# A change to a kernel

A Trainium2 kernel in raw Bass. Each change is traced through the code before it is run; then its result is given, and at the end why.

## The inputs

From the reference program:

~~~python
kernel_name = 'mk_cond_seq_d2_seqx_r2_9f001e'
~~~

The reference program's inputs, by name, type and shape:

~~~text
x: float32 [8, 512, 512]
cond_1024: float32 [8, 512]
mask_BxSxSx11_ik0: int32 [8, 512, 512, 11]
L0_cond_W_self: float32 [512, 1024]
L0_cond_b_self: float32 [512]
L0_cond_w_bias: float32 [11]
L0_cond_b_bias: float32 []
L0_cond_Wq: float32 [2, 512, 512]
L0_cond_bq: float32 [2, 512]
L0_cond_Wk: float32 [2, 512, 512]
L0_cond_bk: float32 [2, 512]
L0_cond_Wout: float32 [2, 16, 32, 512]
L0_cond_bout: float32 [2, 512]
L1_cond_ln_g: float32 [512]
L1_cond_ln_b: float32 [512]
L1_cond_Wg: float32 [512, 512]
L1_cond_bg: float32 [512]
L1_cond_Wb: float32 [512, 512]
L1_cond_bb: float32 [512]
L1_cond_Wqkv: float32 [1536, 512]
L1_cond_bqkv: float32 [1536]
L1_cond_Wp: float32 [512, 512]
L1_cond_bp: float32 [512]
L1_cond_W1: float32 [2048, 512]
L1_cond_b1: float32 [2048]
L1_cond_W2: float32 [512, 2048]
L1_cond_b2: float32 [512]
~~~

## The kernel

This version passes the check below. Parts that the changes do not touch are left out, as marked.

~~~python
from contextlib import ExitStack
import concourse.bass as bass
from concourse import mybir
F32 = mybir.dt.float32
F32R = mybir.dt.float32r
I32 = mybir.dt.int32
ALU = mybir.AluOpType
ACT = mybir.ActivationFunctionType
AX = mybir.AxisListType.X
P = 128
B, N, D = 8, 512, 512
H = 16
DH = D // H
L = 11
NK = 20
MP = 32
FC = D // P
NT = N // P
HC = P // DH
HK = H * NK
CK = HC * NK
NEG = -9000000000000000.0
EPS = 1e-5
ds = bass.ds
def sems(nc, ctx, names):
    return {n: ctx.enter_context(nc.semaphore(n)) for n in names.split()}
# ... lines 27 to 30 left out
def prologue(nc, t, d):
    with ExitStack() as ctx:
        def sb(name, shape, dt=F32):
            return ctx.enter_context(nc.sbuf_tensor(name, shape, dt))
# ... lines 35 to 48 left out
        ones64 = sb("ones64", [P, 64])
# ... lines 50 to 55 left out
        bank = ctx.enter_context(nc.psum_tensor("p_bank", [P, 8, 512], F32))
# ... lines 57 to 62 left out
        def _(sp):
            sp.wait_ge(s["zeroed"], 1)
            sp.dma_start(cond64[:, :, :], d["cond64"]).then_inc(s["cond_in"], 16)
            sp.dma_start(wself_raw[:, :, :], d["wself_t"].rearrange("(c p) o -> p c o", p=P)).then_inc(s["ld_wself"], 16)
            for c in range(FC):
                sp.dma_start(x20[:, c, :].rearrange("p (b m) -> p b m", b=B)[:, :, 0:NK],
                             d["x_t"][:, :, c, 0:NK].rearrange("b p m -> p b m")).then_inc(s["ld_x20"], 16)
            sp.dma_start(hot20[:, :], d["hot20"]).then_inc(s["ld_hot"], 16)
            sp.dma_start(wk[:, :, :, :], d["wk_t"].rearrange("e (c p) o -> p e c o", p=P)).then_inc(s["ld_wk"], 16)
            sp.dma_start(wq[:, :, :, :], d["wq"].rearrange("e (c p) o -> p e c o", p=P)).then_inc(s["ld_wq"], 16)
            sp.dma_start(wout[:, :, :, :], d["wout_t"].rearrange("e (c p) o -> p e c o", p=P)).then_inc(s["ld_wout"], 16)
            sp.dma_start(wg[:, :, :], d["wg_t"].rearrange("(c p) o -> p c o", p=P)).then_inc(s["ld_gb"], 16)
            sp.dma_start(wb[:, :, :], d["wb_t"].rearrange("(c p) o -> p c o", p=P)).then_inc(s["ld_gb"], 16)
            for e in range(2):
                for g in range(2):
                    sp.wait_ge(s["v_done"], 2 * e + g + 1)
                    for part in range(2):
                        sp.dma_start(d["v_rows"][part, e, g * P:(g + 1) * P, :],
                                     vparts[:, g, part, :].bitcast(F32)).then_inc(s["st_v"], 16)
                for f in range(FC):
                    i = FC * e + f
                    sp.wait_ge(s["m_done_dve"], FC * (i + 1))
                    sp.wait_ge(s["m_done_act"], FC * (i + 1))
                    sp.dma_start(d["m_rows"][:, :, f, e, :].rearrange("b p k -> p b k"),
                                 mout[:, i % 2, :, :]).then_inc((s["st_m0"], s["st_m1"])[i % 2], 16)
            sp.wait_ge(s["gb_step"], 6)
            sp.dma_start(d["gb_rows"][:, 0, :], gs8[:, :]).then_inc(s["st_gb"], 16)
            sp.dma_start(d["gb_rows"][:, 1, :], bs8[:, :]).then_inc(s["st_gb"], 16)
            sp.wait_ge(s["st_gb"], 32)
            sp.wait_ge(s["st_v"], 16 * 8)
            sp.wait_ge(s["st_m0"], 16 * FC)
            sp.wait_ge(s["st_m1"], 16 * FC)
        @block.gpsimd
        def _(pool):
            nc.gpsimd.memset(x20[:, :, :], 0.0).then_inc(s["zeroed"], 1)
            nc.gpsimd.memset(ones64[:, :], 1.0).then_inc(s["zeroed"], 1)
            nc.gpsimd.memset(kdiag[:, :, :, :], 0.0).then_inc(s["zeroed"], 1)
            pool.wait_ge(s["w1_hi"], 1)
            nc.gpsimd.tensor_tensor(t["w1l"][:, :, :], wself_raw[:, 0:FC, :], t["w1h"][:, :, :].bitcast(F32),
                                    ALU.subtract).then_inc(s["w1_split"], 1)
        @block.scalar
        def _(act):
            act.dma_start(bq64[:, :, :, :], d["bq64"]).then_inc(s["bq_in"], 16)
            act.dma_start(t["bself"][:, :], d["b_self"]).then_inc(s["ld_const"], 16)
            act.dma_start(bout2[:, :, :], d["bout"]).then_inc(s["ld_const"], 16)
            act.dma_start(t["ident"][:, :], d["ident"]).then_inc(s["ld_const"], 16)
            act.dma_start(t["hot"][:, :], d["hot"]).then_inc(s["ld_const"], 16)
            act.dma_start(t["wbias"][:, :], d["w_bias"].partition_broadcast(P)).then_inc(s["ld_const"], 16)
            act.dma_start(t["bbias"][:, :], d["b_bias"].partition_broadcast(P)).then_inc(s["ld_const"], 16)
            act.dma_start(bk[:, :, :], d["bk"]).then_inc(s["ld_small"], 16)
            for row, src in ((bg8, d["bg"]), (bb8, d["bb"]), (lng8, d["ln_g"]), (lnb8, d["ln_b"])):
                act.dma_start(row[:, :], src.partition_broadcast(B)).then_inc(s["ld_small"], 16)
            act.wait_ge(s["ld_const"], 16 * 6)
            for o in range(FC):
                act.wait_ge(s["sf_ready"], o + 1)
                nc.scalar.activation(sf20[:, o, :], bank[:, 4 + o, 0:B * MP], ACT.Identity,
                                     bias=t["bself"][:, o:o + 1]).then_inc(s["sf_done"], 1)
            for i in range(2 * FC):
                if i >= 2:
                    act.wait_ge((s["st_m0"], s["st_m1"])[i % 2], 16 * (i // 2))
                for h in range(FC):
                    act.wait_ge(s["m_ready"], 2 * (FC * i + h) + 2)
                    nc.scalar.activation(mout[:, i % 2, 4:8, h * CK:(h + 1) * CK],
                                         bank[:, 2 * (h % 2) + 1, 0:4 * CK].rearrange("p (b k) -> p b k", b=4),
                                         ACT.Copy).then_inc(s["m_done_act"], 1)
# ... lines 128 to 130 left out
            nc.vector.tensor_copy(t["sq"][:, :], bank[0:64, 0, :]).then_inc(s["sq_hi"], 1)
            dve.wait_ge(s["sq_hi"], 1)
            nc.vector.tensor_tensor(t["sq"][32:64, :], bank[32:64, 0, :], t["sq"][32:64, :].bitcast(F32),
                                    ALU.subtract).then_inc(s["sq_split"], 1)
# ... lines 135 to 210 left out
                nc.tensor.matmul(out, t["sq"][:, o * P:(o + 1) * P], z20[:, :], start=True, stop=False)
# ... lines 212 to 266 left out
def graph(nc, t, d):
    with ExitStack() as ctx:
        def sb(name, shape, dt=F32):
            return ctx.enter_context(nc.sbuf_tensor(name, shape, dt))
        xraw = sb("xraw", [P, FC, N])
        xh, xl = sb("xh", [P, FC, N], F32R), sb("xl", [P, FC, N], F32R)
        xn = sb("xn", [P, NT, D])
        adj = sb("adj", [P, NT * 2 * NK, L], I32)
        adjw = sb("adjw", [P, NT * 2 * NK, L])
        cnt, vb, mask, blocked, cadd = (sb(n, [P, NT, 2, NK]) for n in ("cnt", "vb", "mask", "blocked", "cadd"))
        m = sb("m", [P, FC, 2, HK])
        vdiag = sb("vdiag", [CK, 2, 2, FC, P], F32R)
        z = sb("z", [64, N], F32R)
        sf = sb("sf", [P, FC, N])
        ot = sb("ot", [P, FC, N])
        e = sb("e", [P, NT, 2, H, NK])
        mx, sm, rc = (sb(n, [P, NT, 2 * H]) for n in ("mx", "sm", "rc"))
        wth, wtl = sb("wth", [CK, 2, N], F32R), sb("wtl", [CK, 2, N], F32R)
        st = sb("st", [P, NT, 6])
        mv = sb("mv", [P, NT, 2])
        ve, rstd, mhalf = sb("ve", [P, NT]), sb("rstd", [P, NT]), sb("mhalf", [P, NT])
        ln = sb("ln", [P, NT, D])
        hout = sb("hout", [P, FC, N])
        gcol, bcol = sb("gcol", [P, FC, B]), sb("bcol", [P, FC, B])
        onesr = sb("onesr", [64, P], F32R)
        ones64 = sb("g_ones64", [P, 64])
        bank = ctx.enter_context(nc.psum_tensor("g_bank", [P, 8, 512], F32))
        s = sems(nc, ctx, "x_t_in x_in adj_in m_in v_in gb_in set_up xh_done xl_done rs_ready z_done sf_ready "
                          "sf_done adj_step sc_ready mult_done add_done mx_done sub_done exp_done sum_done "
                          "rc_done w_done wtr_ready wh_done wl_done att_mm att_done back_ready h_done "
                          "st_done mv_done ve_done rstd_done ln_done lnt_ready lnt_done h_stored t_stored")
        block = ctx.enter_context(nc.Block())
        def heads(x):
            return x.unsqueeze(2).broadcast_to([P, 2, H, NK])
        def keys(x):
            return x.unsqueeze(2).broadcast_to([P, 2 * H, NK])
        @block.sync
        def _(sp):
# ... lines 305 to 309 left out
            def load_first(b):
                sp.dma_start(xraw[:, :, :], d["x_t"][ds(b, 1)].rearrange("o p c n -> (o p) c n")).then_inc(s["x_t_in"], 16)
            def load_adj(b):
                sp.dma_start(adj[:, :, :], d["adj"][ds(b, 1)].rearrange("o p k l -> (o p) k l")).then_inc(s["adj_in"], 16)
            def load_m(b):
                sp.dma_start(m[:, :, :, :], d["m_rows"][ds(b, 1)].rearrange("o p c e k -> (o p) c e k")).then_inc(s["m_in"], 16)
            def load_v(b):
                for part in range(2):
                    for dr in range(2):
                        for j in range(HC):
                            sp.dma_start(
                                vdiag[NK * j:NK * j + NK, part, dr, :, DH * j:DH * j + DH].bitcast(F32),
                                d["v_rows"][part, dr, ds(b * MP, NK), :].rearrange(
                                    "m (c j g) -> m c j g", c=FC, j=HC)[:, :, j, :]).then_inc(s["v_in"], 16)
            def load_x(b):
                sp.dma_start(xn[:, :, :], d["x"][ds(b, 1)].rearrange("o (t p) f -> (o p) t f", p=P)).then_inc(s["x_in"], 16)
            def stores(b, at):
                sp.wait_ge(s["h_done"], at[0])
                sp.dma_start(d["h_rows"][ds(b, 1)].rearrange("o p t f -> (o p) t f"), xn[:, :, :]).then_inc(s["h_stored"], 16)
                sp.wait_ge(s["lnt_done"], at[0])
                sp.dma_start(d["t_rows"][ds(b, 1)].rearrange("o p c n -> (o p) c n"), hout[:, :, :]).then_inc(s["t_stored"], 16)
            load_first(0)
            load_adj(0)
            load_m(0)
            load_v(0)
            load_x(0)
            def step(b):
                const = isinstance(b, int)
                four, one16, eight = (b * k if const else sp.snap(b * k) for k in (4, 16, 8))
                prev = b - 1 if const else sp.snap(b - 1)
                sp.wait_ge(s["rs_ready"], b)
                sp.wait_ge(s["xl_done"], b)
                load_first(b)
                sp.wait_ge(s["adj_step"], 6 * b)
                load_adj(b)
                sp.wait_ge(s["sc_ready"], four)
                load_m(b)
                sp.wait_ge(s["att_mm"], eight)
                load_v(b)
                stores(prev, (four,))
                sp.wait_ge(s["h_stored"], one16)
                sp.wait_ge(s["ln_done"], four)
                load_x(b)
            step(1)
            with sp.Fori(2, B) as b:
                step(b)
            stores(B - 1, (4 * B,))
            sp.wait_ge(s["h_stored"], 16 * B)
            sp.wait_ge(s["t_stored"], 16 * B)
        @block.gpsimd
        def _(pool):
            nc.gpsimd.memset(vdiag[:, :, :, :, :].bitcast(F32), 0.0).then_inc(s["set_up"], 1)
            nc.gpsimd.memset(onesr[:, :].bitcast(F32), 1.0).then_inc(s["set_up"], 1)
            nc.gpsimd.memset(ones64[:, :], 1.0).then_inc(s["set_up"], 1)
            nc.gpsimd.memset(mhalf[:, :], -0.5).then_inc(s["set_up"], 1)
            def front(b):
                pool.wait_ge(s["xh_done"], b + 1)
                pool.wait_ge(s["sf_ready"], 4 * b)
                nc.gpsimd.tensor_tensor(xl[:, :, :], xraw[:, :, :], xh[:, :, :].bitcast(F32),
                                        ALU.subtract).then_inc(s["xl_done"], 1)
            def softmax(b):
                for i in range(NT + 2):
                    if i < NT:
                        pool.wait_ge(s["mult_done"], 4 * b + i + 1)
                        nc.gpsimd.tensor_tensor(e[:, i], e[:, i], heads(cadd[:, i]), ALU.add).then_inc(s["add_done"], 1)
                    if i >= 2:
                        pool.wait_ge(s["rc_done"], 4 * b + i - 1)
                        pool.wait_ge(s["exp_done"], 4 * b + i - 1)
                        v = e[:, i - 2].rearrange("p e h k -> p (e h) k")
                        nc.gpsimd.tensor_tensor(v, v, keys(rc[:, i - 2]), ALU.mult).then_inc(s["w_done"], 1)
            def back(b):
                pool.wait_ge(s["ve_done"], 2 * b + 2)
                nc.gpsimd.tensor_tensor(rstd[:, :], ve[:, :], mhalf[:, :], ALU.pow).then_inc(s["rstd_done"], 1)
            pool.wait_ge(s["set_up"], 4)
            front(0)
            softmax(0)
            def step(b):
                front(b)
                back(b - 1)
                softmax(b)
            step(1)
            with pool.Fori(2, B) as b:
                step(b)
            back(B - 1)
        @block.scalar
        def _(act):
            act.wait_ge(s["gb_in"], 16 * 2 * FC)
            def self_features(b):
                for o in range(FC):
                    act.wait_ge(s["sf_ready"], 4 * b + o + 1)
                    act.wait_ge(s["att_done"], 4 * b)
                    nc.scalar.activation(sf[:, o, :], bank[:, (o + 1) % 2, :], ACT.Identity,
                                         bias=t["bself"][:, o:o + 1]).then_inc(s["sf_done"], 1)
            def exps(b):
                for i in range(NT):
                    act.wait_ge(s["sub_done"], 4 * b + i + 1)
                    nc.scalar.activation(e[:, i], e[:, i], ACT.Exp).then_inc(s["exp_done"], 1)
            def weights_t(b):
                for i in range(2 * FC):
                    act.wait_ge(s["wtr_ready"], 8 * b + i + 1)
                    act.wait_ge(s["att_mm"], 8 * b + max(i - 1, 0))
                    nc.scalar.activation(wth[:, i % 2, :], bank[0:CK, 6 + i % 2, :], ACT.Copy).then_inc(s["wh_done"], 1)
            def scale_ln(b, prev16):
                act.wait_ge(s["t_stored"], prev16)
                for f in range(FC):
                    act.wait_ge(s["lnt_ready"], 4 * b + f + 1)
                    nc.scalar.activation(hout[:, f, :], bank[:, 6 + f % 2, :], ACT.Identity,
                                         bias=bcol[:, f, ds(b, 1)], scale=gcol[:, f, ds(b, 1)]).then_inc(s["lnt_done"], 1)
            self_features(0)
            exps(0)
            def step(b):
                weights_t(b - 1)
                self_features(b)
                scale_ln(b - 1, 16 * b - 16)
                exps(b)
            step(1)
            with act.Fori(2, B) as b:
                step(b)
            weights_t(B - 1)
            scale_ln(B - 1, 16 * B - 16)
        @block.vector
        def _(dve):
            def front(b):
                dve.wait_ge(s["x_t_in"], 16 * b + 16)
                dve.wait_ge(s["sf_ready"], 4 * b)
                nc.vector.tensor_copy(xh[:, :, :], xraw[:, :, :]).then_inc(s["xh_done"], 1)
            def nonzero_rows(b):
                dve.wait_ge(s["rs_ready"], b + 1)
                dve.wait_ge(s["sf_ready"], 4 * b)
                nc.vector.tensor_scalar(z[:, :], bank[0:64, 0, :], 0.0, t["hot"][:, ds(b, 1)],
                                        ALU.not_equal, ALU.mult).then_inc(s["z_done"], 1)
            def labels(b):
                dve.wait_ge(s["adj_in"], 16 * b + 16)
                dve.wait_ge(s["w_done"], 4 * b)
                flat = "p t e k -> p (t e k)"
                wl = t["wbias"][:, :].unsqueeze(1).broadcast_to([P, NT * 2 * NK, L])
                nc.vector.tensor_tensor(adjw[:, :, :], adj[:, :, :], wl, ALU.mult).then_inc(s["adj_step"], 1)
                nc.vector.tensor_reduce(cnt[:].rearrange(flat), adj[:, :, :], AX, ALU.add).then_inc(s["adj_step"], 1)
                dve.wait_ge(s["adj_step"], 6 * b + 1)
                nc.vector.tensor_reduce(vb[:].rearrange(flat), adjw[:, :, :], AX, ALU.add).then_inc(s["adj_step"], 1)
                dve.wait_ge(s["adj_step"], 6 * b + 2)
                nc.vector.tensor_scalar(mask[:].rearrange(flat), cnt[:].rearrange(flat), 0.0, None,
                                        ALU.is_gt).then_inc(s["adj_step"], 1)
                nc.vector.tensor_scalar(blocked[:].rearrange(flat), cnt[:].rearrange(flat), 0.0, NEG,
                                        ALU.is_le, ALU.mult).then_inc(s["adj_step"], 1)
                dve.wait_ge(s["adj_step"], 6 * b + 5)
                nc.vector.scalar_tensor_tensor(cadd[:].rearrange(flat), vb[:].rearrange(flat), t["bbias"][:, 0:1],
                                               blocked[:].rearrange(flat), ALU.add, ALU.add).then_inc(s["adj_step"], 1)
            def softmax(b):
                dve.wait_ge(s["adj_step"], 6 * b + 6)
                dve.wait_ge(s["wtr_ready"], 8 * b)
                for i in range(NT + 2):
                    if i < NT:
                        dve.wait_ge(s["sc_ready"], 4 * b + i + 1)
                        sc = bank[:, 2 + 2 * (i % 2):4 + 2 * (i % 2), 0:HK].rearrange("p e (h k) -> p e h k", h=H)
                        nc.vector.tensor_tensor(e[:, i], sc, heads(mask[:, i]), ALU.mult).then_inc(s["mult_done"], 1)
                    if 1 <= i <= NT:
                        v = e[:, i - 1].rearrange("p e h k -> p (e h) k")
                        dve.wait_ge(s["add_done"], 4 * b + i)
                        nc.vector.tensor_reduce(mx[:, i - 1], v, AX, ALU.max).then_inc(s["mx_done"], 1)
                        dve.wait_ge(s["mx_done"], 4 * b + i)
                        nc.vector.tensor_tensor(v, v, keys(mx[:, i - 1]), ALU.subtract).then_inc(s["sub_done"], 1)
                    if i >= 2:
                        v = e[:, i - 2].rearrange("p e h k -> p (e h) k")
                        dve.wait_ge(s["exp_done"], 4 * b + i - 1)
                        nc.vector.tensor_reduce(sm[:, i - 2], v, AX, ALU.add).then_inc(s["sum_done"], 1)
                        dve.wait_ge(s["sum_done"], 4 * b + i - 1)
                        nc.vector.reciprocal(rc[:, i - 2], sm[:, i - 2]).then_inc(s["rc_done"], 1)
            def attention(b):
                dve.wait_ge(s["sf_done"], 4 * b + 4)
                dve.wait_ge(s["back_ready"], 4 * b)
                for i in range(2 * FC + 1):
                    if i < 2 * FC:
                        dve.wait_ge(s["wh_done"], 8 * b + i + 1)
                        nc.vector.tensor_tensor(wtl[:, i % 2, :], bank[0:CK, 6 + i % 2, :],
                                                wth[:, i % 2, :].bitcast(F32), ALU.subtract).then_inc(s["wl_done"], 1)
                    if i >= 2 and i % 2 == 0:
                        c = i // 2 - 1
                        dve.wait_ge(s["att_mm"], 8 * b + 2 * c + 2)
                        nc.vector.scalar_tensor_tensor(ot[:, c, :], bank[:, (c + 1) % 2, :], t["boutc"][:, c:c + 1],
                                                       sf[:, c, :], ALU.add, ALU.add).then_inc(s["att_done"], 1)
            def residual_ln(b):
                dve.wait_ge(s["x_in"], 16 * b + 16)
                dve.wait_ge(s["lnt_ready"], 4 * b)
                for i in range(NT):
                    dve.wait_ge(s["back_ready"], 4 * b + i + 1)
                    nc.vector.scalar_tensor_tensor(xn[:, i, :], bank[:, 6 + i % 2, :], 0.0, xn[:, i, :],
                                                   ALU.max, ALU.add).then_inc(s["h_done"], 1)
                for i in range(NT):
                    dve.wait_ge(s["h_done"], 4 * b + i + 1)
                    if i:
                        dve.wait_ge(s["st_done"], 4 * b + i)
                    nc.vector.bn_stats(st[:, i, :], xn[:, i, :]).then_inc(s["st_done"], 1)
                    if i:
                        nc.vector.bn_aggr(mv[:, i - 1, :], st[:, i - 1, :]).then_inc(s["mv_done"], 1)
                dve.wait_ge(s["st_done"], 4 * b + NT)
                dve.wait_ge(s["mv_done"], 4 * b + NT - 1)
                nc.vector.tensor_scalar(ve[:, 0:NT - 1], mv[:, 0:NT - 1, 1], EPS, None, ALU.add).then_inc(s["ve_done"], 1)
                nc.vector.bn_aggr(mv[:, NT - 1, :], st[:, NT - 1, :]).then_inc(s["mv_done"], 1)
                dve.wait_ge(s["mv_done"], 4 * b + NT)
                nc.vector.tensor_scalar(ve[:, NT - 1:NT], mv[:, NT - 1:NT, 1], EPS, None, ALU.add).then_inc(s["ve_done"], 1)
                dve.wait_ge(s["rstd_done"], b + 1)
                for i in range(NT):
                    nc.vector.tensor_scalar(ln[:, i, :], xn[:, i, :], mv[:, i, 0:1], rstd[:, i:i + 1],
                                            ALU.subtract, ALU.mult).then_inc(s["ln_done"], 1)
            front(0)
            nonzero_rows(0)
            labels(0)
            softmax(0)
            def step(b):
                front(b)
                attention(b - 1)
                nonzero_rows(b)
                labels(b)
                residual_ln(b - 1)
                softmax(b)
            step(1)
            with dve.Fori(2, B) as b:
                step(b)
            attention(B - 1)
            residual_ln(B - 1)
        @block.tensor
        def _(pe):
            def self_features(b):
                pe.wait_ge(s["x_t_in"], 16 * b + 16)
                pe.wait_ge(s["att_done"], 4 * b)
                for f in range(FC):
                    last = nc.tensor.matmul(bank[0:64, 0, :], ones64[:, :], xraw[:, f, :],
                                            start=f == 0, stop=f == FC - 1)
                last.then_inc(s["rs_ready"], 1)
                pe.wait_ge(s["xh_done"], b + 1)
                pe.wait_ge(s["xl_done"], b + 1)
                for o in range(FC):
                    if o == 1:
                        pe.wait_ge(s["z_done"], b + 1)
                    if o >= 2:
                        pe.wait_ge(s["sf_done"], 4 * b + o - 1)
                    out, col = bank[:, (o + 1) % 2, :], slice(o * P, (o + 1) * P)
                    for f in range(FC):
                        mm3(nc, out, t["w1h"][:, f, col], t["w1l"][:, f, col], xh[:, f, :], xl[:, f, :], f == 0, False)
                    if o == 0:
                        pe.wait_ge(s["z_done"], b + 1)
                    nc.tensor.matmul(out, t["sq"][:, col], z[:, :], start=False, stop=True).then_inc(s["sf_ready"], 1)
            def scores(b):
                pe.wait_ge(s["m_in"], 16 * b + 16)
                pe.wait_ge(s["sf_done"], 4 * b + 4)
                for i in range(NT):
                    pe.wait_ge(s["mult_done"], 4 * b + max(i - 1, 0))
                    for dr in range(2):
                        out = bank[:, 2 + 2 * (i % 2) + dr, 0:HK]
                        for f in range(FC):
                            nc.tensor.matmul(out, sf[:, f, i * P:(i + 1) * P], m[:, f, dr, :],
                                             start=f == 0, stop=False)
                        last = nc.tensor.matmul(out, onesr[:, :],
                                                t["bias_rows"][:, ds(b, 1), dr, :].rearrange("p o k -> p (o k)"),
                                                start=False, stop=True)
                    last.then_inc(s["sc_ready"], 1)
            def attention(b):
                pe.wait_ge(s["w_done"], 4 * b + 4)
                pe.wait_ge(s["v_in"], 16 * 16 * b + 16 * 16)
                pe.wait_ge(s["sf_done"], 4 * b + 4)
                pe.wait_ge(s["lnt_done"], 4 * b)
                for i in range(2 * FC + 1):
                    if i < 2 * FC:
                        c, dr = divmod(i, 2)
                        if i >= 2:
                            pe.wait_ge(s["wl_done"], 8 * b + i - 1)
                        for n in range(NT):
                            last = nc.tensor.transpose(
                                bank[0:CK, 6 + i % 2, n * P:(n + 1) * P],
                                e[:, n, dr, HC * c:HC * c + HC, :].rearrange("p h k -> p (h k)"), t["ident"][:, :])
                        last.then_inc(s["wtr_ready"], 1)
                    if i >= 1:
                        k = i - 1
                        c, dr = divmod(k, 2)
                        pe.wait_ge(s["wl_done"], 8 * b + k + 1)
                        if dr == 0 and c >= 2:
                            pe.wait_ge(s["att_done"], 4 * b + c - 1)
                        last = mm3(nc, bank[:, (c + 1) % 2, :], vdiag[:, 0, dr, c, :], vdiag[:, 1, dr, c, :],
                                   wth[:, k % 2, :], wtl[:, k % 2, :], dr == 0, dr == 1)
                        last.then_inc(s["att_mm"], 1)
            def back(b):
                pe.wait_ge(s["att_done"], 4 * b + 4)
                pe.wait_ge(s["wl_done"], 8 * b + 8)
                for i in range(NT):
                    if i >= 2:
                        pe.wait_ge(s["h_done"], 4 * b + i - 1)
                    for f in range(FC):
                        last = nc.tensor.transpose(bank[:, 6 + i % 2, f * P:(f + 1) * P],
                                                   ot[:, f, i * P:(i + 1) * P], t["ident"][:, :])
                    last.then_inc(s["back_ready"], 1)
            def ln_t(b):
                pe.wait_ge(s["ln_done"], 4 * b + 4)
                pe.wait_ge(s["h_done"], 4 * b + 4)
                for f in range(FC):
                    if f >= 2:
                        pe.wait_ge(s["lnt_done"], 4 * b + f - 1)
                    for i in range(NT):
                        last = nc.tensor.transpose(bank[:, 6 + f % 2, i * P:(i + 1) * P],
                                                   ln[:, i, f * P:(f + 1) * P], t["ident"][:, :])
                    last.then_inc(s["lnt_ready"], 1)
            pe.wait_ge(s["set_up"], 4)
            self_features(0)
            scores(0)
            def step(b):
                attention(b - 1)
                self_features(b)
                back(b - 1)
                ln_t(b - 1)
                scores(b)
            step(1)
            with pe.Fori(2, B) as b:
                step(b)
            attention(B - 1)
            back(B - 1)
            ln_t(B - 1)
def split_weights(nc, t, d):
    with ExitStack() as ctx:
        raw = ctx.enter_context(nc.sbuf_tensor("w_raw", [P, 4, FC, D], F32))
# ... lines 629 to 634 left out
        def _(sp):
            for k in range(4):
                src = d["wqkv_t"][:, k, :] if k < 3 else d["wp_t"]
                sp.dma_start(raw[:, k], src.rearrange("(c p) o -> p c o", p=P)).then_inc(w_in[k], 16)
        @block.vector
        def _(dve):
            for k in range(4):
                dve.wait_ge(w_in[k], 16)
                nc.vector.tensor_copy(dst[k][0], raw[:, k]).then_inc(s["w_hi"], 1)
                dve.wait_ge(s["w_hi"], k + 1)
                nc.vector.tensor_tensor(dst[k][1], raw[:, k], dst[k][0].bitcast(F32), ALU.subtract).then_inc(s["w_lo"], 1)
def attention(nc, t, d):
    with ExitStack() as ctx:
        def sb(name, shape, dt=F32):
            return ctx.enter_context(nc.sbuf_tensor(name, shape, dt))
# ... lines 650 to 653 left out
        sq, sk = sb("sq_stack", [P, 2, HC, N], F32R), sb("sk_stack", [P, 2, HC, N], F32R)
# ... lines 655 to 662 left out
        ln = sb("ln2", [P, NT, D])
# ... lines 664 to 666 left out
        st, mv = sb("st2", [P, NT, 6]), sb("mv2", [P, NT, 2])
        ve, rstd, mhalf = sb("ve2", [P, NT]), sb("rstd2", [P, NT]), sb("mhalf2", [P, NT])
        bank = ctx.enter_context(nc.psum_tensor("a_bank", [P, 8, 512], F32))
        O, DEN = 4, 5
# ... lines 671 to 675 left out
        STK = 16 * 24
# ... lines 677 to 765 left out
                nc.gpsimd.tensor_tensor(rstd[:, :], ve[:, :], mhalf[:, :], ALU.pow).then_inc(s["rstd_done"], 1)
# ... lines 767 to 784 left out
        def _(act):
            act.wait_ge(s["ld_c"], 64)
            def project(b, c):
                g = 4 * b + c
                if not (isinstance(b, int) and g == 0):
                    prev = (b, c - 1) if c else (b - 1, FC - 1)
                    act.wait_ge(stk[prev[1] % 2], STK * (use(*prev) + 1))
                act.wait_ge(s["q_ready"], g + 1)
                nc.scalar.activation(qh[:, :], bank[:, 6, :], ACT.Identity, bias=bqc[:, c:c + 1]).then_inc(s["qh_done"], 1)
                act.wait_ge(s["k_ready"], g + 1)
                nc.scalar.activation(kh[:, :], bank[:, 7, :], ACT.Identity, bias=bkc[:, c:c + 1]).then_inc(s["kh_done"], 1)
            def shift_rows(b, c):
                g = 4 * b + c
                if not (isinstance(b, int) and g == 0):
                    prev = (b, c - 1) if c else (b - 1, FC - 1)
                    act.wait_ge(shf[prev[1] % 2], 32 * (use(*prev) + 1))
                act.wait_ge(s["sh_ready"], g + 1)
                nc.scalar.activation(shrow[:, :], bank[0:2 * HC, 2, :], ACT.Copy).then_inc(s["shrow_done"], 1)
            def exps(b, c):
                g = 4 * b + c
                for i in range(8):
                    if not (isinstance(b, int) and 8 * g + i - 3 <= 0):
                        act.wait_ge(s["pv_done"], 8 * g + i - 3)
                    for k in range(2):
                        act.wait_ge(s["et_ready"], 16 * g + 2 * i + k + 1)
                        nc.scalar.activation(pt[:, i % 4, k, :], bank[:, k, :], ACT.Exp).then_inc(s["exp_done"], 1)
            def batch(b, more):
                for c in range(FC):
                    shift_rows(b, c)
                    exps(b, c)
                    if c < 2 or more:
                        project(*ahead(b, c, 2))
            project(0, 0)
            project(0, 1)
            batch(0, True)
            with act.Fori(1, B - 1) as b:
                batch(b, True)
            batch(B - 1, False)
# ... lines 823 to 934 left out
        def _(pe):
# ... lines 936 to 959 left out
            def scores(b, c, i):
                g = 4 * b + c
                if i == 0:
                    pe.wait_ge(stk[c % 2], STK * (use(b, c) + 1))
                    pe.wait_ge(s["shrow_done"], g)
                if i < 2:
                    pe.wait_ge(s["emax_done"], 16 * g)
                else:
                    pe.wait_ge(s["emax_done"], 16 * g + i - 1)
                j, n = divmod(i, NT)
                nc.tensor.matmul(bank[:, 2 + i % 2, :], sq[0:3 * DH, c % 2, j, n * P:(n + 1) * P],
                                 sk[0:3 * DH, c % 2, j, :], start=True, stop=True).then_inc(s["e_ready"], 1)
# ... lines 972 to 1021 left out
            E_AT = [0, 3, 3, 3, 3, 2, 2, 0]
# ... lines 1023 to 1051 left out
def program(nc, d):
    d["gb_rows"] = nc.dram_tensor("gb_rows", [B, 2, D], F32, kind="Internal").ap()
    d["v_rows"] = nc.dram_tensor("v_rows", [2, 2, B * MP, D], F32, kind="Internal").ap()
    d["m_rows"] = nc.dram_tensor("m_rows", [B, P, FC, 2, HK], F32, kind="Internal").ap()
    d["h_rows"] = nc.dram_tensor("h_rows", [B, P, NT, D], F32, kind="Internal").ap()
    d["t_rows"] = nc.dram_tensor("t_rows", [B, P, FC, N], F32, kind="Internal").ap()
    t = {}
    with ExitStack() as outer:
        t["ident"] = outer.enter_context(nc.sbuf_tensor("ident", [P, P], F32))
        with ExitStack() as ctx:
            def sb(name, shape, dt=F32):
                return ctx.enter_context(nc.sbuf_tensor(name, shape, dt))
            t["w1h"], t["w1l"] = sb("w1h", [P, FC, D], F32R), sb("w1l", [P, FC, D], F32R)
            t["sq"] = sb("sq", [64, D], F32R)
            t["hot"] = sb("hot", [64, B])
            t["bself"], t["boutc"] = sb("bself", [P, FC]), sb("boutc", [P, FC])
            t["wbias"], t["bbias"] = sb("wbias", [P, L]), sb("bbias", [P, 1])
# ... lines 1069 to 1071 left out
        with ExitStack() as ctx:
            def wt(name, width):
                return ctx.enter_context(nc.sbuf_tensor(name, [P, FC, width], F32R))
# ... lines 1075 to 1078 left out
def kernel(**inputs):
# ... lines 1080 to 1088 left out
    adj = a["mask_BxSxSx11_ik0"]
# ... lines 1090 to 1100 left out
    hot = np.zeros((64, B), np.float32)
    for b in range(B):
        hot[b, b] = hot[32 + b, b] = 1.0
# ... lines 1104 to 1133 left out
    for name, v in arrays.items():
        v = np.ascontiguousarray(v)
        feed["in_" + name] = v
        drams[name] = nc.dram_tensor("in_" + name, v.shape, mb.dt.from_np(v.dtype), kind="ExternalInput").ap()
    d = dict(drams)
    d["out"] = nc.dram_tensor("out_y", (B, N, D), mb.dt.float32, kind="ExternalOutput").ap()
# ... lines 1140 to 1143 left out
~~~

## The check

Each version is built for the chip and then run in the instruction-level simulator with its race detector on. The run must end, and the outputs must be finite and agree with the reference within bounds. A version can fail by a data race, a semaphore race, a deadlock, NaN or inf, wrong values, a read of memory that it has not written, or a refusal by the build. The simulator fills memory that was never written with NaN and refuses most reads of bytes that still belong to an earlier tile.

## Change 1, to the kernel above

~~~diff
--- before.py
+++ after.py
@@ -277,25 +277,33 @@
         m = sb("m", [P, FC, 2, HK])
         vdiag = sb("vdiag", [CK, 2, 2, FC, P], F32R)
         z = sb("z", [64, N], F32R)
-        sf = sb("sf", [P, FC, N])
+        sf2 = sb("sf", [P, 2, FC, N])
         ot = sb("ot", [P, FC, N])
         e = sb("e", [P, NT, 2, H, NK])
         mx, sm, rc = (sb(n, [P, NT, 2 * H]) for n in ("mx", "sm", "rc"))
         wth, wtl = sb("wth", [CK, 2, N], F32R), sb("wtl", [CK, 2, N], F32R)
         st = sb("st", [P, NT, 6])
         mv = sb("mv", [P, NT, 2])
-        ve, rstd, mhalf = sb("ve", [P, NT]), sb("rstd", [P, NT]), sb("mhalf", [P, NT])
+        ve, rstd, nmr, mhalf = (sb(n, [P, NT]) for n in ("ve", "rstd", "nmr", "mhalf"))
         ln = sb("ln", [P, NT, D])
         hout = sb("hout", [P, FC, N])
         gcol, bcol = sb("gcol", [P, FC, B]), sb("bcol", [P, FC, B])
         onesr = sb("onesr", [64, P], F32R)
         ones64 = sb("g_ones64", [P, 64])
         bank = ctx.enter_context(nc.psum_tensor("g_bank", [P, 8, 512], F32))
-        s = sems(nc, ctx, "x_t_in x_in adj_in m_in v_in gb_in set_up xh_done xl_done rs_ready z_done sf_ready "
+        SFB = (0, 6, 7, 1)
+        s = sems(nc, ctx, "x_t_in x_in adj_in m_in v_in gb_in set_up xh_done xl_done rs_ready z_done adjf_done adjw_done nmr_done sf_ready "
                           "sf_done adj_step sc_ready mult_done add_done mx_done sub_done exp_done sum_done "
                           "rc_done w_done wtr_ready wh_done wl_done att_mm att_done back_ready h_done "
                           "st_done mv_done ve_done rstd_done ln_done lnt_ready lnt_done h_stored t_stored")
         block = ctx.enter_context(nc.Block())
+        def steps(eng, step):
+            step(1, 1, False)
+            step(2, 0, False)
+            with eng.Fori(1, B // 2 - 1) as k:
+                step(2 * k + 1, 1, False)
+                step(2 * k + 2, 0, False)
+            step(B - 1, 1, True)
         def heads(x):
             return x.unsqueeze(2).broadcast_to([P, 2, H, NK])
         def keys(x):
@@ -323,37 +331,45 @@
                                     "m (c j g) -> m c j g", c=FC, j=HC)[:, :, j, :]).then_inc(s["v_in"], 16)
             def load_x(b):
                 sp.dma_start(xn[:, :, :], d["x"][ds(b, 1)].rearrange("o (t p) f -> (o p) t f", p=P)).then_inc(s["x_in"], 16)
-            def stores(b, at):
-                sp.wait_ge(s["h_done"], at[0])
+            def store_h(b, four):
+                sp.wait_ge(s["h_done"], four)
                 sp.dma_start(d["h_rows"][ds(b, 1)].rearrange("o p t f -> (o p) t f"), xn[:, :, :]).then_inc(s["h_stored"], 16)
-                sp.wait_ge(s["lnt_done"], at[0])
+            def store_t(b, four):
+                sp.wait_ge(s["lnt_done"], four)
                 sp.dma_start(d["t_rows"][ds(b, 1)].rearrange("o p c n -> (o p) c n"), hout[:, :, :]).then_inc(s["t_stored"], 16)
+            def step(b, par, last):
+                if not last:
+                    sp.wait_ge(s["rs_ready"], b + 1)
+                    load_first(b + 1)
+                    sp.wait_ge(s["adj_step"], 5 * b + 5)
+                    load_adj(b + 1)
+                if not (isinstance(b, int) and b == 1):
+                    store_t(b - 2, 4 * b - 4)
+                sp.wait_ge(s["att_mm"], 8 * b)
+                load_v(b)
+                store_h(b - 1, 4 * b)
+                sp.wait_ge(s["h_stored"], 16 * b)
+                sp.wait_ge(s["ln_done"], 4 * b)
+                load_x(b)
+                if not last:
+                    sp.wait_ge(s["sc_ready"], 4 * b + 4)
+                    load_m(b + 1)
             load_first(0)
             load_adj(0)
             load_m(0)
             load_v(0)
             load_x(0)
-            def step(b):
-                const = isinstance(b, int)
-                four, one16, eight = (b * k if const else sp.snap(b * k) for k in (4, 16, 8))
-                prev = b - 1 if const else sp.snap(b - 1)
-                sp.wait_ge(s["rs_ready"], b)
-                sp.wait_ge(s["xl_done"], b)
-                load_first(b)
-                sp.wait_ge(s["adj_step"], 6 * b)
-                load_adj(b)
-                sp.wait_ge(s["sc_ready"], four)
-                load_m(b)
-                sp.wait_ge(s["att_mm"], eight)
-                load_v(b)
-                stores(prev, (four,))
-                sp.wait_ge(s["h_stored"], one16)
-                sp.wait_ge(s["ln_done"], four)
-                load_x(b)
-            step(1)
-            with sp.Fori(2, B) as b:
-                step(b)
-            stores(B - 1, (4 * B,))
+            sp.wait_ge(s["xl_done"], 1)
+            sp.wait_ge(s["rs_ready"], 1)
+            load_first(1)
+            sp.wait_ge(s["adj_step"], 5)
+            load_adj(1)
+            sp.wait_ge(s["sc_ready"], 4)
+            load_m(1)
+            steps(sp, step)
+            store_t(B - 2, 4 * B - 4)
+            store_h(B - 1, 4 * B)
+            store_t(B - 1, 4 * B)
             sp.wait_ge(s["h_stored"], 16 * B)
             sp.wait_ge(s["t_stored"], 16 * B)
         @block.gpsimd
@@ -367,6 +383,10 @@
                 pool.wait_ge(s["sf_ready"], 4 * b)
                 nc.gpsimd.tensor_tensor(xl[:, :, :], xraw[:, :, :], xh[:, :, :].bitcast(F32),
                                         ALU.subtract).then_inc(s["xl_done"], 1)
+            def label_products(b):
+                pool.wait_ge(s["adjf_done"], b + 1)
+                nc.gpsimd.tensor_tensor(adjw[:, :, :], adjw[:, :, :], t["wbias"][:, :].unsqueeze(1).broadcast_to(
+                    [P, NT * 2 * NK, L]), ALU.mult).then_inc(s["adjw_done"], 1)
             def softmax(b):
                 for i in range(NT + 2):
                     if i < NT:
@@ -380,26 +400,45 @@
             def back(b):
                 pool.wait_ge(s["ve_done"], 2 * b + 2)
                 nc.gpsimd.tensor_tensor(rstd[:, :], ve[:, :], mhalf[:, :], ALU.pow).then_inc(s["rstd_done"], 1)
+            def step(b, par, last):
+                if not last:
+                    front(b + 1)
+                back(b - 1)
+                softmax(b)
+                if not last:
+                    label_products(b + 1)
             pool.wait_ge(s["set_up"], 4)
             front(0)
+            label_products(0)
+            front(1)
             softmax(0)
-            def step(b):
-                front(b)
-                back(b - 1)
-                softmax(b)
-            step(1)
-            with pool.Fori(2, B) as b:
-                step(b)
+            label_products(1)
+            steps(pool, step)
             back(B - 1)
         @block.scalar
         def _(act):
             act.wait_ge(s["gb_in"], 16 * 2 * FC)
-            def self_features(b):
+            def front(b):
+                act.wait_ge(s["x_t_in"], 16 * b + 16)
+                act.wait_ge(s["sf_ready"], 4 * b)
+                nc.scalar.activation(xh[:, :, :], xraw[:, :, :], ACT.Copy).then_inc(s["xh_done"], 1)
+            def self_features(b, par):
+                act.wait_ge(s["att_done"], 4 * b - 4 if not isinstance(b, int) else max(4 * b - 4, 0))
                 for o in range(FC):
                     act.wait_ge(s["sf_ready"], 4 * b + o + 1)
-                    act.wait_ge(s["att_done"], 4 * b)
-                    nc.scalar.activation(sf[:, o, :], bank[:, (o + 1) % 2, :], ACT.Identity,
+                    nc.scalar.activation(sf2[:, par, o, :], bank[:, SFB[o], :], ACT.Identity,
                                          bias=t["bself"][:, o:o + 1]).then_inc(s["sf_done"], 1)
+            def normalise(b):
+                act.wait_ge(s["lnt_ready"], 4 * b)
+                act.wait_ge(s["rstd_done"], b + 1)
+                act.wait_ge(s["nmr_done"], b + 1)
+                for i in range(NT):
+                    nc.scalar.activation(ln[:, i, :], xn[:, i, :], ACT.Identity, bias=nmr[:, i:i + 1],
+                                         scale=rstd[:, i:i + 1]).then_inc(s["ln_done"], 1)
+            def labels_float(b):
+                act.wait_ge(s["adj_in"], 16 * b + 16)
+                act.wait_ge(s["adj_step"], 5 * b)
+                nc.scalar.activation(adjw[:, :, :], adj[:, :, :], ACT.Copy).then_inc(s["adjf_done"], 1)
             def exps(b):
                 for i in range(NT):
                     act.wait_ge(s["sub_done"], 4 * b + i + 1)
@@ -415,48 +454,52 @@
                     act.wait_ge(s["lnt_ready"], 4 * b + f + 1)
                     nc.scalar.activation(hout[:, f, :], bank[:, 6 + f % 2, :], ACT.Identity,
                                          bias=bcol[:, f, ds(b, 1)], scale=gcol[:, f, ds(b, 1)]).then_inc(s["lnt_done"], 1)
-            self_features(0)
+            def step(b, par, last):
+                self_features(b, par)
+                if not (isinstance(b, int) and b == 1):
+                    scale_ln(b - 2, 16 * b - 32)
+                if not last:
+                    front(b + 1)
+                weights_t(b - 1)
+                normalise(b - 1)
+                exps(b)
+                if not last:
+                    labels_float(b + 1)
+            front(0)
+            labels_float(0)
+            self_features(0, 0)
+            front(1)
             exps(0)
-            def step(b):
-                weights_t(b - 1)
-                self_features(b)
-                scale_ln(b - 1, 16 * b - 16)
-                exps(b)
-            step(1)
-            with act.Fori(2, B) as b:
-                step(b)
+            labels_float(1)
+            steps(act, step)
+            scale_ln(B - 2, 16 * B - 32)
             weights_t(B - 1)
+            normalise(B - 1)
             scale_ln(B - 1, 16 * B - 16)
         @block.vector
         def _(dve):
-            def front(b):
-                dve.wait_ge(s["x_t_in"], 16 * b + 16)
-                dve.wait_ge(s["sf_ready"], 4 * b)
-                nc.vector.tensor_copy(xh[:, :, :], xraw[:, :, :]).then_inc(s["xh_done"], 1)
             def nonzero_rows(b):
                 dve.wait_ge(s["rs_ready"], b + 1)
                 dve.wait_ge(s["sf_ready"], 4 * b)
-                nc.vector.tensor_scalar(z[:, :], bank[0:64, 0, :], 0.0, t["hot"][:, ds(b, 1)],
+                nc.vector.tensor_scalar(z[:, :], bank[0:64, 1, :], 0.0, t["hot"][:, ds(b, 1)],
                                         ALU.not_equal, ALU.mult).then_inc(s["z_done"], 1)
             def labels(b):
                 dve.wait_ge(s["adj_in"], 16 * b + 16)
                 dve.wait_ge(s["w_done"], 4 * b)
                 flat = "p t e k -> p (t e k)"
-                wl = t["wbias"][:, :].unsqueeze(1).broadcast_to([P, NT * 2 * NK, L])
-                nc.vector.tensor_tensor(adjw[:, :, :], adj[:, :, :], wl, ALU.mult).then_inc(s["adj_step"], 1)
                 nc.vector.tensor_reduce(cnt[:].rearrange(flat), adj[:, :, :], AX, ALU.add).then_inc(s["adj_step"], 1)
-                dve.wait_ge(s["adj_step"], 6 * b + 1)
+                dve.wait_ge(s["adjw_done"], b + 1)
                 nc.vector.tensor_reduce(vb[:].rearrange(flat), adjw[:, :, :], AX, ALU.add).then_inc(s["adj_step"], 1)
-                dve.wait_ge(s["adj_step"], 6 * b + 2)
+                dve.wait_ge(s["adj_step"], 5 * b + 1)
                 nc.vector.tensor_scalar(mask[:].rearrange(flat), cnt[:].rearrange(flat), 0.0, None,
                                         ALU.is_gt).then_inc(s["adj_step"], 1)
                 nc.vector.tensor_scalar(blocked[:].rearrange(flat), cnt[:].rearrange(flat), 0.0, NEG,
                                         ALU.is_le, ALU.mult).then_inc(s["adj_step"], 1)
-                dve.wait_ge(s["adj_step"], 6 * b + 5)
+                dve.wait_ge(s["adj_step"], 5 * b + 4)
                 nc.vector.scalar_tensor_tensor(cadd[:].rearrange(flat), vb[:].rearrange(flat), t["bbias"][:, 0:1],
                                                blocked[:].rearrange(flat), ALU.add, ALU.add).then_inc(s["adj_step"], 1)
             def softmax(b):
-                dve.wait_ge(s["adj_step"], 6 * b + 6)
+                dve.wait_ge(s["adj_step"], 5 * b + 5)
                 dve.wait_ge(s["wtr_ready"], 8 * b)
                 for i in range(NT + 2):
                     if i < NT:
@@ -475,7 +518,7 @@
                         nc.vector.tensor_reduce(sm[:, i - 2], v, AX, ALU.add).then_inc(s["sum_done"], 1)
                         dve.wait_ge(s["sum_done"], 4 * b + i - 1)
                         nc.vector.reciprocal(rc[:, i - 2], sm[:, i - 2]).then_inc(s["rc_done"], 1)
-            def attention(b):
+            def attention(b, par):
                 dve.wait_ge(s["sf_done"], 4 * b + 4)
                 dve.wait_ge(s["back_ready"], 4 * b)
                 for i in range(2 * FC + 1):
@@ -487,10 +530,9 @@
                         c = i // 2 - 1
                         dve.wait_ge(s["att_mm"], 8 * b + 2 * c + 2)
                         nc.vector.scalar_tensor_tensor(ot[:, c, :], bank[:, (c + 1) % 2, :], t["boutc"][:, c:c + 1],
-                                                       sf[:, c, :], ALU.add, ALU.add).then_inc(s["att_done"], 1)
+                                                       sf2[:, par, c, :], ALU.add, ALU.add).then_inc(s["att_done"], 1)
             def residual_ln(b):
                 dve.wait_ge(s["x_in"], 16 * b + 16)
-                dve.wait_ge(s["lnt_ready"], 4 * b)
                 for i in range(NT):
                     dve.wait_ge(s["back_ready"], 4 * b + i + 1)
                     nc.vector.scalar_tensor_tensor(xn[:, i, :], bank[:, 6 + i % 2, :], 0.0, xn[:, i, :],
@@ -509,48 +551,46 @@
                 dve.wait_ge(s["mv_done"], 4 * b + NT)
                 nc.vector.tensor_scalar(ve[:, NT - 1:NT], mv[:, NT - 1:NT, 1], EPS, None, ALU.add).then_inc(s["ve_done"], 1)
                 dve.wait_ge(s["rstd_done"], b + 1)
-                for i in range(NT):
-                    nc.vector.tensor_scalar(ln[:, i, :], xn[:, i, :], mv[:, i, 0:1], rstd[:, i:i + 1],
-                                            ALU.subtract, ALU.mult).then_inc(s["ln_done"], 1)
-            front(0)
+                nc.vector.scalar_tensor_tensor(nmr[:, :], mv[:, :, 0], -1.0, rstd[:, :],
+                                               ALU.mult, ALU.mult).then_inc(s["nmr_done"], 1)
+            def step(b, par, last):
+                attention(b - 1, 1 - par)
+                residual_ln(b - 1)
+                softmax(b)
+                if not last:
+                    nonzero_rows(b + 1)
+                    labels(b + 1)
             nonzero_rows(0)
             labels(0)
             softmax(0)
-            def step(b):
-                front(b)
-                attention(b - 1)
-                nonzero_rows(b)
-                labels(b)
-                residual_ln(b - 1)
-                softmax(b)
-            step(1)
-            with dve.Fori(2, B) as b:
-                step(b)
-            attention(B - 1)
+            nonzero_rows(1)
+            labels(1)
+            steps(dve, step)
+            attention(B - 1, 1)
             residual_ln(B - 1)
         @block.tensor
         def _(pe):
             def self_features(b):
                 pe.wait_ge(s["x_t_in"], 16 * b + 16)
-                pe.wait_ge(s["att_done"], 4 * b)
+                if not (isinstance(b, int) and b == 0):
+                    pe.wait_ge(s["att_done"], 4 * b - 4)
+                    pe.wait_ge(s["h_done"], 4 * b - 4)
                 for f in range(FC):
-                    last = nc.tensor.matmul(bank[0:64, 0, :], ones64[:, :], xraw[:, f, :],
+                    last = nc.tensor.matmul(bank[0:64, 1, :], ones64[:, :], xraw[:, f, :],
                                             start=f == 0, stop=f == FC - 1)
                 last.then_inc(s["rs_ready"], 1)
                 pe.wait_ge(s["xh_done"], b + 1)
                 pe.wait_ge(s["xl_done"], b + 1)
                 for o in range(FC):
-                    if o == 1:
+                    if o == FC - 1:
                         pe.wait_ge(s["z_done"], b + 1)
-                    if o >= 2:
-                        pe.wait_ge(s["sf_done"], 4 * b + o - 1)
-                    out, col = bank[:, (o + 1) % 2, :], slice(o * P, (o + 1) * P)
+                    out, col = bank[:, SFB[o], :], slice(o * P, (o + 1) * P)
                     for f in range(FC):
                         mm3(nc, out, t["w1h"][:, f, col], t["w1l"][:, f, col], xh[:, f, :], xl[:, f, :], f == 0, False)
-                    if o == 0:
-                        pe.wait_ge(s["z_done"], b + 1)
-                    nc.tensor.matmul(out, t["sq"][:, col], z[:, :], start=False, stop=True).then_inc(s["sf_ready"], 1)
-            def scores(b):
+                for o in range(FC):
+                    nc.tensor.matmul(bank[:, SFB[o], :], t["sq"][:, o * P:(o + 1) * P], z[:, :],
+                                     start=False, stop=True).then_inc(s["sf_ready"], 1)
+            def scores(b, par):
                 pe.wait_ge(s["m_in"], 16 * b + 16)
                 pe.wait_ge(s["sf_done"], 4 * b + 4)
                 for i in range(NT):
@@ -558,7 +598,7 @@
                     for dr in range(2):
                         out = bank[:, 2 + 2 * (i % 2) + dr, 0:HK]
                         for f in range(FC):
-                            nc.tensor.matmul(out, sf[:, f, i * P:(i + 1) * P], m[:, f, dr, :],
+                            nc.tensor.matmul(out, sf2[:, par, f, i * P:(i + 1) * P], m[:, f, dr, :],
                                              start=f == 0, stop=False)
                         last = nc.tensor.matmul(out, onesr[:, :],
                                                 t["bias_rows"][:, ds(b, 1), dr, :].rearrange("p o k -> p (o k)"),
@@ -567,7 +607,7 @@
             def attention(b):
                 pe.wait_ge(s["w_done"], 4 * b + 4)
                 pe.wait_ge(s["v_in"], 16 * 16 * b + 16 * 16)
-                pe.wait_ge(s["sf_done"], 4 * b + 4)
+                pe.wait_ge(s["sf_done"], (4 * b + 8) if not isinstance(b, int) else min(4 * b + 8, 4 * B))
                 pe.wait_ge(s["lnt_done"], 4 * b)
                 for i in range(2 * FC + 1):
                     if i < 2 * FC:
@@ -600,7 +640,7 @@
                     last.then_inc(s["back_ready"], 1)
             def ln_t(b):
                 pe.wait_ge(s["ln_done"], 4 * b + 4)
-                pe.wait_ge(s["h_done"], 4 * b + 4)
+                pe.wait_ge(s["sf_done"], (4 * b + 12) if not isinstance(b, int) else min(4 * b + 12, 4 * B))
                 for f in range(FC):
                     if f >= 2:
                         pe.wait_ge(s["lnt_done"], 4 * b + f - 1)
@@ -608,18 +648,18 @@
                         last = nc.tensor.transpose(bank[:, 6 + f % 2, i * P:(i + 1) * P],
                                                    ln[:, i, f * P:(f + 1) * P], t["ident"][:, :])
                     last.then_inc(s["lnt_ready"], 1)
+            def step(b, par, last):
+                self_features(b)
+                if not (isinstance(b, int) and b == 1):
+                    ln_t(b - 2)
+                attention(b - 1)
+                back(b - 1)
+                scores(b, par)
             pe.wait_ge(s["set_up"], 4)
             self_features(0)
-            scores(0)
-            def step(b):
-                attention(b - 1)
-                self_features(b)
-                back(b - 1)
-                ln_t(b - 1)
-                scores(b)
-            step(1)
-            with pe.Fori(2, B) as b:
-                step(b)
+            scores(0, 0)
+            steps(pe, step)
+            ln_t(B - 2)
             attention(B - 1)
             back(B - 1)
             ln_t(B - 1)
~~~

### Trace

1. Hunks, in order.
 - Declarations: `sf2` is [P, 2, FC, N], `nmr` is new, `SFB = (0, 6, 7, 1)`, semaphores `adjf_done`, `adjw_done`, `nmr_done` are new, and `steps` runs batches in pairs.
 - Sync: stores are split, loads of `xraw`, `adj` and `m` run one batch further ahead, and the waits are rewritten.
 - GpSimd: `label_products` works in place on `adjw`; `front(b + 1)` runs a batch early.
 - Scalar: takes the `xh` copy, `normalise` and `labels_float`; `scale_ln` lags by two.
 - Vector: loses those; `adj_step` has 5 increments per batch; `nmr` is added.
 - Tensor: row sums move to bank 1, self features to banks 0, 6, 7, 1; `ln_t` lags by two.

2. Loop cover. `steps` gives 1, 2, then k=1: 3, 4, k=2: 5, 6, then 7. Parity 1 goes with odd batches, and the tail `attention(B - 1, 1)` reads batch 7's half. All eight batches are covered.

3. Space. The graph scope adds up to about 133 KB per partition with the 8 KiB growth. The printed outer tensors add roughly 40 KB more, including an inferred `bias_rows` of about 20 KB. Some declarations are left out, but the total is far from 208 KiB.

4. PSUM banks 6 and 7 in `self_features(b)`. Could `back(b - 2)` still be read? `h_done >= 4 * b - 4` covers all of `residual_ln(b - 2)`. Could `scale_ln(b - 3)` still read? `attention(b - 2)` has already waited for `lnt_done >= 4b - 8`, which is batches 0 to b-3. `ln_t(b - 2)` then waits for `sf_done >= 4b + 4`, so the new self features have left those banks.

5. Banks 0 and 1. `att_done >= 4b - 4` covers the reads of `attention(b - 2)`. Row sums in bank 1 are read for `z`; o == 3 reuses bank 1 after `z_done >= b + 1`. `attention(b - 1)` waits for `sf_done >= 4b + 4`. The four groups stay open together, but in four different banks, so no `first_mm` clears another's bits.

6. `sf2`. `self_features(2, 0)` on Scalar overwrites batch 0's half. `att_done >= 4` closes the Vector reads; `sf_ready` of batch 2 is posted after `scores(0)` on the tensor queue, whose matmuls complete in program order.

7. Labels. Batch 1: `labels_float(1)` waits `adj_in >= 32` and `adj_step >= 5`; the product waits `adjf_done >= 2`; the `vb` reduction waits `adjw_done >= 2`. Steps 1 to 5 are `cnt`, `vb`, `mask`, `blocked`, `cadd`; `cadd` waits `5b + 4`. `load_adj(b + 1)` waits `5b + 5`, which follows both readers of `adj`.

8. Normalisation. (x - mean) * rstd equals x * rstd + nmr with nmr = -mean * rstd. `nmr` is written after `rstd_done` and after `mv_done` 4b+4. `normalise(b)` waits `nmr_done >= b + 1`, and `lnt_ready >= 4b` guards `ln`. `load_x` waits for both `ln_done` and `h_stored`. The next write of `nmr` follows `wh_done` of a later `weights_t`, which Scalar issues after `normalise`.

9. Progress at step b=3. Tensor needs `z_done` 4, which Vector posts at the end of step 2 once `rs_ready` is 4. The row sums need `x_t_in` 64, loaded in sync step 2, and `att_done` 8 and `h_done` 8, from Vector step 2. `ln_t(1)` needs `ln_done` 8, from Scalar step 2. No cycle shows. At the end, `min(4 * b + 12, 4 * B)` caps the tail wait at 32.

10. `xraw`. Its readers for batch b are the row-sum matmuls, Scalar's `xh` copy and GpSimd's `xl` subtraction. The prologue load of batch 1 waits `xl_done >= 1` and `rs_ready >= 1`, which covers all three. The step's load waits only for `sp.wait_ge(s["rs_ready"], b + 1)`. The former `xl_done` wait is gone. Does another chain supply it?

11. Try b = 1, where `load_first(2)` overwrites batch 1. `rs_ready` reaches 2 when the row sums of `self_features(1)` finish. Before them the tensor queue waits `x_t_in >= 32`, `att_done >= 0`, `h_done >= 0`; the waits for `xh_done` and `xl_done` come after the increment. Earlier on that queue `scores(0)` needs `mult_done` at most 2 (i = 3 gives 3 - 1). Vector posts multiplies 1 and 2 before its first `add_done` wait, since i = 1 multiplies first. So no GpSimd softmax instruction stands in the chain.

12. Also in that chain are `adj_step` 5 and thus `adjw_done` 1. On GpSimd `label_products(0)` comes before `front(1)`, so it proves nothing about `front(1)`. Sync's earlier waits `xl_done >= 1`, `rs_ready >= 1`, `adj_step >= 5` and `sc_ready >= 4` are all about batch 0. `front(1)` on Scalar likewise has only the earlier `sf_done` increments before it; `exps(0)`, which follows it, is not needed by `scores(0)`.

13. Hence the DMA of batch 2 into `xraw` is unordered with GpSimd's read `xraw[:, :, :]` for `xl` of batch 1, and with Scalar's read for `xh`. Both reads probably finish early while the tensor engine runs forty score matmuls, but duration is not an ordering edge. If they are late, batch 1's high or low part would be taken from batch 2.

14. Later trips. For b = 2, GpSimd `front(2)` precedes `back(0)` in step 1; Vector's `softmax(1)` follows `rstd_done >= 1`, and `scores(1)` follows that. This gives an edge through GpSimd's posting order for b >= 2. The Trainium skill's GPSIMD page warns that consecutive Pool instructions are no barrier between its cores, so even that edge is weak. The b = 1 case lacks it entirely.

15. The other moved loads hold: `load_m(b + 1)` after `sc_ready >= 4b + 4`, `load_v(b)` after `att_mm >= 8b`. `hout` is guarded by `t_stored >= 16b - 32`, which is the count of batches 0 to b-3.

16. Weighing. Space, banks, label counts and progress close. The sole fault found is the missing order between the `xraw` readers and the next load, first met at `load_first(2)` in `step(1)`. The forecast is that the race detector reports a data race on `xraw`.

Verdict before the run: it fails with a data race (chance of passing: 12 in 100).

### Result

The version failed with a data race.

~~~text
RaceCondition: Single-core race (core 0)
WRITE(xraw) without proper synchronization with prior op READ(xraw) which is Pool instruction #16, but this WRITE is only synchronized with Pool instructions through #15. The current op is SDMA packets on HWDGE queue of SP (qSPDynamicHW) engines 0,1,2,3,4,5,6,7,8,9,10,11,12,13,14,15 (#61 on engine 0).
Prior Instruction I-1126 :  PL TensorTensor wait:S[sf_ready]>=4 out=[dt.float32r@xl_set:[[2048, 128], [1, 2048]]] in=[dt.float32@xraw_set:[[2048, 128], [1, 2048]], dt.float32@xh_set:[[2048, 128], [1, 2048]]] op=AluOpType.subtract  update:S[xl_done]++1
Current Instruction I-750 :  SP DMACopy wait:S[rs_ready]>=2 out=[dt.float32@xraw_set:[[2048, 128], [1, 2048]]] in=[dt.float32@in_x_t_set+524288:[[2048, 128], [1, 2048]]] queue=qSPDynamicHW mode=Copy oob_is_err=True cce_op=AluOpType.bypass single_packet=False ant_dge_precooked=True  update:S[x_t_in]+=16
~~~

## Trying a fix

Steps 10 to 13 found this fault. Pool instruction #16 (I-1126) is `front(1)`: it waits `sf_ready` >= 4 and reads `xraw`. I-750, waiting `rs_ready` >= 2, is `load_first(2)` in `step(1)`. The load needs `xl_done` >= `b + 1`, which also implies Scalar's `xh` read.

~~~diff
--- before.py
+++ after.py
@@ -341,4 +341,5 @@
                 if not last:
                     sp.wait_ge(s["rs_ready"], b + 1)
+                    sp.wait_ge(s["xl_done"], b + 1)
                     load_first(b + 1)
                     sp.wait_ge(s["adj_step"], 5 * b + 5)
~~~

`front(b)` on GpSimd posts `xl_done` number b + 1 only after `xh_done` b + 1, so the new wait orders the load after both reads; `rs_ready` orders it after the row sums. That increment comes from the prologue or the step before and needs only batch b in `xraw`, so no cycle appears. The other moved loads and bank reuses recount correctly. The remaining risk is a fault elsewhere that this early stop concealed. Chance of passing: 88 in 100.

The patched version passed the check.

The run confirms that the load is now ordered after every read of `xraw`; the patched version was not run on a chip. The patch cures the fault and gives up only the load's start before the `xl` subtraction ends. The forecast's "needs only batch b in `xraw`" is false: `front(b)` on both engines also waits for `sf_ready >= 4b`. The preceding batch's self features supply that, so no cycle follows.

## Why change 1 failed

The rule comes from the code: a buffer's next load must be ordered, by waits or explicit drains, directly or through a chain, after the completion of every compute engine's read of the data that it overwrites. Before the change, `sp.wait_ge(s["xl_done"], b)` stood before `load_first(b)` and protected it. On a chip nothing orders the pair either, so late readers could take batch 2's data; the corruption was not run.

The trace in hindsight. The trace's forecast was right, by the right cause. Steps 10 to 12 decided it.

Step 14 is false where it says "so even that edge is weak". The Trainium skill's GPSIMD page warns about a next Pool instruction reading another core's partitions. Here `rstd_done` is posted when all eight cores have finished `back(0)`, and each core starts it only after its share of `front(2)`. Both cover 128 partitions, so the edge orders `front(2)`.

Step 4 is false where it says that `h_done >= 4 * b - 4` "covers all of `residual_ln(b - 2)`". `h_done` counts only the four residual adds, not the statistics after them. Those adds are that function's only reads of banks 6 and 7, so the bank reuse still holds.

Step 12 is false where it says that `front(1)` on Scalar has "only the earlier `sf_done` increments before it". The increments of `xh_done` by `front(0)` and of `adjf_done` by `labels_float(0)` also precede it. None of these comes after `front(1)`, so the missing order stands.

Step 3 rested partly on an inferred `bias_rows` size and left-out declarations; the build accepted the space. The patched version's pass settles, for the simulator, the bank, label-count and progress doubts of steps 4 to 9.

To carry over. When a load is moved a batch ahead or its waits are rewritten, list every engine that reads the buffer and check that each read of the batch being overwritten is still ordered before the load, by a direct wait or through a chain; try the first trip, where later chains may not exist yet.
